# A change to a kernel

A Trainium2 kernel in raw Bass. Each change is traced through the code before it is run; then its result is given, and at the end why.

## The inputs

From the reference program:

~~~python
kernel_name = 'mk_xattn_ffn_d1_seqx_r4_17b2b6'
~~~

The reference program's inputs, by name, type and shape:

~~~text
x: float32 [1, 2048, 256]
ctx_1024: float32 [1, 1601, 256]
L0_xattn_w1: float32 [256, 1024]
L0_xattn_b1: float32 [1024]
L0_xattn_w2: float32 [1024, 256]
L0_xattn_b2: float32 [256]
L0_xattn_g1: float32 [256]
L0_xattn_beta1: float32 [256]
L0_xattn_g2: float32 [256]
L0_xattn_beta2: float32 [256]
L0_xattn_g3: float32 [256]
L0_xattn_beta3: float32 [256]
L0_ffn_wg: float32 [8, 256]
L0_ffn_w1: float32 [8, 512, 256]
L0_ffn_w3: float32 [8, 512, 256]
L0_ffn_w2: float32 [8, 256, 512]
~~~

## The kernel

This version passes the check below. Parts that the changes do not touch are left out, as marked.

~~~python
import numpy as np
import concourse.bass as bass
from concourse import mybir
from contextlib import ExitStack
F32, F16, U32, I32 = mybir.dt.float32, mybir.dt.float16, mybir.dt.uint32, mybir.dt.int32
ALU = mybir.AluOpType
ACT = mybir.ActivationFunctionType
X = mybir.AxisListType.X
P = 128
S, D = 2048, 256
L = 1601
DFF = 1024
NE, NI = 8, 512
# ... lines 14 to 18 left out
KF = DFF // P
KI = NI // P
CH = 4 * P
TB = 4
NB = NT // TB
def full_tiles(blocks):
    return -(-(blocks * TB * TOP * P - NE * (P - 1)) // P)
PHASES = ((NB - 2, 0, full_tiles(NB - 2)),
          (NB - 1, full_tiles(NB - 2), full_tiles(NB - 1)),
          (NB, full_tiles(NB - 1), (TOP * S + NE * (P - 1)) // P))
EPS = 1e-5
WS = 64.0
SM = float(D) ** -0.5
MASKED = -60000.0
GS = 1024.0
SELF_SHIFT = -6.0
NP = KD * 2 + KI * D // CH
NJ = (TOP * S + NE * (P - 1)) // P
# ... lines 37 to 44 stand in the diff
    with ExitStack() as ctx:
        def sb(name, shape, dt=F32):
            return ctx.enter_context(nc.sbuf_tensor(name, shape, dt))
        def sem(name):
            return ctx.enter_context(nc.semaphore(name))
        hrow = nc.dram_tensor("hrow", (S + SPARE * P, 2 * D), F16, kind="Internal").ap()
        ident = sb("ident", [P, P])
        ident16 = sb("ident16", [P, P], F16)
        mask = sb("mask", [P, P], F16)
        tri = sb("tri", [P, P], F16)
        ones = sb("ones", [P, P], F16)
        expo = sb("expo", [P, TB])
        bridge = sb("bridge", [P, 3])
# ... lines 58 to 66 left out
        b1c = sb("b1c", [P, KF])
        w1m = sb("w1m", [P, KD * DFF])
        w2s = sb("w2s", [P, 2, KF, D], F16)
# ... lines 70 to 125 left out
        shift = sb("shift", [P, 1])
# ... lines 127 to 182 left out
        past = q_home(1, 0, [P, PHASES[2][2] - PHASES[2][1], NE - 1])
        jump = q_home(1, (PHASES[2][2] - PHASES[2][1]) * (NE - 1), [P, PHASES[2][2] - PHASES[2][1], NE - 1])
# ... lines 185 to 189 left out
        before = inside(qst, 7 * NJ, [P, NJ], U32)
        tkey = inside(qst, 8 * NJ, [P, NJ])
        N2 = PHASES[2][2] - PHASES[2][1]
# ... lines 193 to 208 left out
        def pairs_of(p):
            return PHASES[p][0] * TB * TOP
        def hot_tiles(p):
            n = PHASES[p][2] - PHASES[p][1]
            return ph[:, 6144:6144 + pairs_of(p) * n].rearrange("p (k n) -> p k n", n=n)
        def spread(p):
            n = PHASES[p][2] - PHASES[p][1]
            home = ph[:, 6848:7424] if p < 2 else xin[:].rearrange("p q m d -> p (q m d)").bitcast(F16)
            return home[:, :pairs_of(p) * 3 * n].rearrange("p (k a n) -> p k a n", a=3, n=n)
        ps = [ctx.enter_context(nc.psum_tensor(f"ps{n}", [P, CH], F32)) for n in range(8)]
        C_CH = -(-L // CH)
        CW = [CH] * (C_CH - 1) + [L - CH * (C_CH - 1)]
        psT = ps[4:6]
        psO = ps[6:8]
        psQ = ps[2:4]
        acc = ps[4:8]
        p16 = probT[:, 1].rearrange("p a t c -> p (a t c)").rearrange("p (s a c) -> p s a c", s=4, a=2)
        names = """vec_in b1_in x_pair x_in0 x_in1 x_in2 x_in3 consts fill_made z_in0 z_in1 z_in2 z_in3 stage_in0 stage_in1 st_hi st_lo
# ... lines 227 to 230 left out
            f_ytr f_yhi f_ylo f_up f_hi f_lo f_dn f_down f_xb
            n_yb n_u n_stat n_agg n_var n_rstd n_nrm n_gam n_cen n_x1 x2_in0 x2_in1
            m_stat m_agg m_var m_rstd m_h m_hhi m_hlo h_t h_tr h_cp h_half r_logit r_lg r_rk r_used r_dl r_exp r_val r_cho r_rank r_run
            h_out x1_out fill_out r_count r_tab r_next r_made r_listed r_list chain links_p
# ... lines 235 to 257 left out
        for k in range(0, KF, 2):
# ... lines 259 to 272 left out
        def wait(eng, name, n):
            eng.wait_ge(sm[name], n)
# ... lines 275 to 327 left out
        def rest_load(sp, m):
# ... lines 329 to 331 left out
            elif 4 <= n < 6:
                wait(sp, "st_lo", G_FF + n - 5)
            else:
                for p in range(len(TURNS)):
                    sp.wait_ge(sm[f"c_t{n // 6}{p}"], 16 * (NT // 2))
                if n in SHARED:
                    wait(sp, "f_up", 3 * KF)
            place, name, _ = rest_place(m)
            sp.dma_start(place, expert_piece(rest[m])[0]).then_inc(sm[name], 16)
        def rest_hi(act_, m):
            piece = expert_piece(rest[m])
            place, name, count = rest_place(m)
            wait(act_, name, count)
            nc.scalar.activation(piece[2], place, ACT.Copy, scale=piece[4]).then_inc(sm["st_hi"], 1)
# ... lines 346 to 367 left out
        LAST_OF = [max(n for n, (j, _) in enumerate(GROUPS) if j == b) for b in range(NB)]
        def width_of(parts):
            return sum((TB - t0) * P for _, t0, _ in parts)
        L0_TRANS = {2: 1, 5: 2, 12: 3}
        L0_STATS = {2: 2, 9: 3}
        L0_NORM = {3: 2, 10: 3}
        L0_LOS = {2: 1, 5: 2, 12: 3}
        L0_VLO = {2: 1, 6: 2, 13: 3}
        S_ROWS = {LAST_OF[j] + LAG: j for j in range(NB - 1)}
        S_NORM = {LAST_OF[j] + LAG + 2: j for j in range(NB - 1)}
        FILL_AT = 8
        Q_AT = LAST_OF[2] + 3
        C_EARLY_AT = NG - 3
        SELF_PIECES = {7: 1}
        SELF_PIECES.update({s: 1 + s % 2 for s in range(14, 22)})
        SELF_PIECES.update({s: 2 - s % 2 for s in range(25, 33)})
        SELF_PIECES.update({s: 1 for s in range(33, NG)})
        assert sum(SELF_PIECES.values()) == N_SELF
# ... lines 386 to 393 stand in the diff
            return ps[2 - 2 * k] if u == NB - 1 else psT[k]
        def pv_sum(i):
            return ps[3][:, D:2 * D] if i == NT - 1 else psO[i % 2][:, :D]
        def q_cols(t):
            return psQ[t][:, P:P + D] if t < 2 else psT[0][:, :D]
        def psU(f):
            return ps[f % 3]
# ... lines 401 to 409 stand in the diff
            return (psO[1] if j == 2 else ps[spare(RANKS_AT) + 1])[:, :TB * NE]
        def count_cols(p):
            return (ps[3], psO[1], ps[spare(RANKS_AT)])[p][:, CH - NE:]
        def list_cols(p):
            bank = ps[3] if p == 0 else ps[spare([n for n in LISTS_AT if LISTS_AT[n] == p][0])]
            return bank[:, :3 * (PHASES[p][2] - PHASES[p][1])]
        def last_bank(a):
            return ps[2 - 2 * ((NJ - 1) % 2) + a][:].bitcast(F16)[:, :CH]
        def x_bank(n):
            if n < 2:
                return ps[2 - 2 * n][:, D:].bitcast(F16)
            return psT[n % 2][:, D:].bitcast(F16)
        block = ctx.enter_context(nc.Block())
# ... lines 423 to 437 left out
        def _(sp):
# ... lines 439 to 461 left out
            def turn(t, p):
# ... lines 463 to 467 left out
                elif t == 1:
# ... lines 469 to 507 left out
                        store_x1(sp, j, range(j * TB + 2 * (i - at), j * TB + 2 * (i - at) + 2))
            def act_turn(n):
                s = n % RING
                if n >= RING:
                    wait(sp, "e_down", n - RING + 1)
                wait(sp, "e_alo", n + 1)
                sp.dma_start_transpose(actT[:, s].rearrange("p a k c -> p (a k) c"),
                                       arow[:, s].rearrange("p a c -> p (a c)")).then_inc(sm[f"e_a{s}"], 16)
            loads(chunk_from(2), chunk_from(2) + len(CHUNK_PIECES[2]))
            for m in range(len(rest)):
                rest_load(sp, m)
            store_x1(sp, 2, range(2 * TB, 3 * TB))
            store_h(sp, 2)
# ... lines 521 to 527 stand in the diff
            for s in range(RING):
                wait(sp, f"e_add{s}", 16 * len(range(s, NJ, RING)))
        @block.gpsimd
        def _(pool):
            g = nc.gpsimd
            inc = lambda r: r.then_inc(sm["consts"], 1)
            inc(g.memset(ident[:], 0.0))
            inc(g.memset(ident16[:], 0.0))
            inc(g.memset(mask[:], 0.0))
            inc(g.memset(expo[:], -0.5))
            inc(g.memset(ones[:], 1.0))
            inc(g.memset(euler, float(np.e)))
            inc(g.memset(minus, -1.0))
            inc(g.memset(tri[:], 1.0))
            inc(g.memset(yvh[:, :, D:], 1.0))
            inc(g.memset(shift[:], SELF_SHIFT))
# ... lines 544 to 628 left out
            def rstd_of(pre, j):
                wait(pool, pre + "var", j + 1)
                g.tensor_tensor(rstd4[:], veps4[:], expo[:], ALU.pow).then_inc(sm[pre + "rstd"], 1)
            def out_scaled(j):
                rstd_of("n_", j)
# ... lines 634 to 668 left out
            def h_norm(j):
                rstd_of("m_", j)
                wait(pool, "m_rstd", j + 1)
                if j:
                    wait(pool, "r_logit", j)
                for m in range(TB):
                    g.tensor_scalar(h4[:, m, :], blk(j)[:, m, :], mv4[:, m, 0:1], rstd4[:, m:m + 1],
                                    ALU.subtract, ALU.mult).then_inc(sm["m_h"], 1)
            for i in range(NT):
# ... lines 678 to 689 left out
                if i - 3 in FIRST:
                    h_norm(FIRST[i - 3])
# ... lines 692 to 703 left out
            rstd_of("n_", 2)
            out_adds(2)
            def phase_of(n):
                return [p for p, (_, n0, n1) in enumerate(PHASES) if n0 <= n < n1][0]
            def rows_of(p):
                return PHASES[p][0] * TB * P if p < 2 else S + SPARE * P
            def gather(n):
                if n >= RING:
                    wait(pool, "e_xtr", n - RING + 1)
                p = phase_of(n)
                wait(pool, "h_out", 16 * PHASES[p][0])
                wait(pool, "x1_out", 16 * TB * min(NB - 1, PHASES[p][0]))
                wait(pool, "r_list", p + 1)
                g.indirect_dma_start(xg[:, n % RING, :], None, hrow[:rows_of(p), :],
                                     bass.IndirectOffsetOnAxis(ridx[:, n:n + 1], 0)).then_inc(sm[f"e_x{n % RING}"], 16)
            def add_done(n):
                wait(pool, f"e_add{n % RING}", 16 * (n // RING + 1))
            def add(n):
                p = phase_of(n)
                wait(pool, "x1_out", 16 * TB * PHASES[p][0])
                alone = n <= RING or n == PHASES[p][1]
# ... lines 725 to 730 left out
                if not alone:
                    if n == PHASES[p][1] + 1 or n == RING + 1:
                        wait(pool, "r_next", p + 1)
                    done = pool.value_load(before[0:1, n:n + 1], min_val=16, max_val=16 * NJ)
                    pool.wait_ge(sm[f"e_add{(n - 1) % RING}"], done)
                    if n % RING != 1:
                        pool.wait_ge(sm[f"e_add{(n - 2) % RING}"], done)
                    g.tensor_tensor(gap[:, n:n + 1], expo[:, 0:1], expo[:, 0:1], ALU.mult)
                wait(pool, "e_y", n + 1)
                g.indirect_dma_start(out[:rows_of(p), :], bass.IndirectOffsetOnAxis(ridx[:, n:n + 1], 0),
                                     ys[:, n % RING, :], None, compute_op=ALU.add
                                     ).then_inc(sm[f"e_add{n % RING}"], 16)
            gather(0)
            gather(1)
# ... lines 745 to 764 stand in the diff
        @block.scalar
        def _(act_):
            a = nc.scalar
            def copy(o, i):
                return a.activation(o, i, ACT.Copy)
            def l0_his(b):
                for k in range(KD):
                    wait(act_, "l0_tr", KD * b + k + 1)
                    copy(yT[:, 0, k, b * TB:(b + 1) * TB, :],
                         ps[2 + k][:].rearrange("p (m t) -> p m t", m=TB)).then_inc(sm["l0_hi"], 1)
                copy(yvh[:, b * TB:(b + 1) * TB, :D], y[:, b * TB:(b + 1) * TB, :]).then_inc(sm["l0_vhi"], 1)
            def c_exps(t, c):
                q, w = t % 2, CW[c]
                act_.wait_ge(sm["c_bias"], t + 1)
                a.activation(row_cols(q, 0, c), ps[c][:, :w], ACT.Exp, bias=nbias[:, q, :], scale=SM)
                a.activation(ps[c][:, :w], ps[c][:, :w], ACT.Exp, bias=nbias[:, q, :], scale=SM,
# ... lines 781 to 790 left out
            def s_exps(s):
                w = width_of(GROUPS[s][1])
                wait(act_, "s_scores", s + 1)
                a.activation(p16[:, s % 4, 0, :w], ps[s % 2][:, :w], ACT.Exp, bias=shift[:], scale=SM).then_inc(sm["s_exp"], 1)
                a.activation(ps[s % 2][:, :w], ps[s % 2][:, :w], ACT.Exp, bias=shift[:], scale=SM).then_inc(sm["s_exp"], 1)
# ... lines 796 to 829 left out
            def relu(u, f):
                n = u * KF + f
                wait(act_, "f_up", n + 1)
                if f >= 4:
                    wait(act_, "f_dn", (KF - 1) * u + f - 3)
# ... lines 835 to 837 left out
            def h_hi(j):
                wait(act_, "m_h", TB * (j + 1))
                if j:
                    wait(act_, "h_out", 16 * j)
                copy(hs[:, :, 0, :], h4).then_inc(sm["m_hhi"], 1)
            def h_copy(j, n):
                wait(act_, "h_tr", 2 * (j - 2) + n + 1)
                copy(hT[:, 2 * n:2 * n + 2].rearrange("p m a k c -> p (m a k c)"),
                     h_bank(j, n)[:].bitcast(F16)).then_inc(sm["h_cp"], 1)
# ... lines 847 to 852 left out
            def ffn(u):
                for f in range(KF):
# ... lines 855 to 859 left out
                    if u == 1 and f == 2:
                        h_hi(0)
                    if u == NB - 1 and f == 2:
                        out_scaled(2)
                    if u > 1:
                        for m in REST_AT[u].get(f, ()):
# ... lines 866 to 868 left out
                if i not in AFTER:
                    c_step(i)
                    continue
                u = AFTER[i]
                y_hi(u)
                for c in range(C_CH):
                    c_exps(i + 1, c)
                ffn(u)
                split_step(split_hi, act_, i + 1)
            h_hi(1)
            y_hi(2)
            for c in range(C_CH):
                c_exps(NT - 1, c)
# ... lines 882 to 888 stand in the diff
            def silu(n, q):
                act_.wait_ge(sm["e_up"], n + 1)
                a.activation(sil[:, q, :], ps[2 * q][:], ACT.Silu, scale=1.0 / WS).then_inc(sm["e_sil"], 1)
            def act_hi(n, s):
                act_.wait_ge(sm["e_act"], n + 1)
                if not (isinstance(n, int) and n < RING):
                    act_.wait_ge(sm[f"e_a{s}"], 4 * (n - s))
                copy(arow[:, s, 0, :], ps[2 * (s % 2) + 1][:]).then_inc(sm["e_ahi"], 1)
            def e_step(n, s, nxt=True):
                silu(n, s % 2)
                if nxt:
                    x_copy(n + 1, 1 - s % 2)
                act_hi(n, s)
            def weighted(n, s):
                act_.wait_ge(sm["e_down"], n + 1)
                wait(act_, "r_list", [p for p in range(3) if n >= PHASES[p][1]][-1] + 1)
                if n < RING:
                    wait(act_, "x1_out", 16 * TB * (NB - 2))
                else:
                    act_.wait_ge(sm[f"e_add{s}"], 4 * (n - s))
# ... lines 909 to 924 stand in the diff
                if n == H_AT - 1:
                    h_hi(NB - 1)
                act_hi(n, n % RING)
                if BEHIND <= n < ACT_END:
                    weighted(n - BEHIND, (n - BEHIND) % RING)
            for n in range(E_LOOP, NJ):
                e_step(n, n % RING, n + 1 < NJ)
            wait(act_, "e_ltr", 1)
            copy(actT[:, (NJ - 1) % RING, 0].rearrange("p k c -> p (k c)"),
                 last_bank(0)).then_inc(sm["e_lcp"], 1)
        @block.tensor
        def _(pe):
            t = nc.tensor
# ... lines 938 to 941 left out
            def l0_trans(b):
                if b:
                    wait(pe, "l0_lo", KD * b)
                for m in range(TB):
                    wait(pe, "l0_nrm", TB * b + m + 1)
                    for k in range(KD):
                        r = t.transpose(ps[2 + k][:, m * P:(m + 1) * P], y[:, b * TB + m, k * P:(k + 1) * P], ident[:])
# ... lines 949 to 959 left out
            def c_scores(t_, cs, first=False):
# ... lines 961 to 963 left out
                elif 0 in cs or first:
                    pe.wait_ge(sm["c_qlo"], 2 if first else t_ + 1)
                for c in cs:
                    if not first and t_ - 2 in FIRST:
                        u = FIRST[t_ - 2]
                        if c < 3:
                            wait(pe, "f_lo", KF * u + (7, 8, 6)[c])
                        elif u:
# ... lines 972 to 979 left out
                    for k in range(KD):
                        r = mm3(ps[c][:, :w], lambda a: qT[:, q, a, k, :],
                                lambda b: zTs[:, b, k, c * CH:c * CH + w], k == 0, k == KD - 1)
                    r.then_inc(sm["c_scores"], 1)
            def warm(n):
                for _ in range(n):
                    t.matmul(acc[0][:], ones[:], ones[:].unsqueeze(1).broadcast_to([P, TB, P]), start=True, stop=True)
            def first_scores():
                for n, (k, a, b) in enumerate(((0, 0, 0), (1, 0, 0), (0, 0, 1), (0, 1, 0), (1, 0, 1), (1, 1, 0))):
                    if n < 2:
                        wait(pe, "l0_hi", k + 1)
                    elif n in (2, 4):
                        wait(pe, "l0_lo", k + 1)
                    t.matmul(ps[0][:], yT[:, a, k, 0, :], yT[:, b, k, 0:TB, :], start=n == 0, stop=False)
                t.matmul(ps[0][:, :P], ident16[:], mask[:], start=False, stop=True).then_inc(sm["s_scores"], 1)
            def s_scores(s):
# ... lines 996 to 999 left out
                for n, (kt, t0, at) in enumerate(parts):
                    o = ps[s % 2][:, at:at + (TB - t0) * P]
# ... lines 1002 to 1005 left out
                    if diag:
                        r = t.matmul(ps[s % 2][:, at:at + P], ident16[:], mask[:], start=False, stop=True)
# ... lines 1008 to 1051 left out
            def c_pv(i):
# ... lines 1053 to 1055 left out
                elif i < NT - 1:
                    pe.wait_ge(sm["c_u"], i - 1)
                else:
                    pe.wait_ge(sm["c_lo"], C_CH * NT)
                    wait(pe, "r_lg", 2)
# ... lines 1061 to 1073 left out
            def y_trans(u):
# ... lines 1075 to 1077 left out
                elif u < NB - 1:
                    wait(pe, "n_u", TB * u)
                else:
                    wait(pe, "f_lo", KF * u - 1)
# ... lines 1082 to 1086 left out
            def up(u, f):
                n = u * KF + f
                if f == 0:
                    wait(pe, "f_ylo", KD * (u + 1))
                if f >= 3:
                    wait(pe, "f_lo", n - 2)
                elif u < NB - 1:
                    pe.wait_ge(sm["c_lo"], C_CH * (AFTER_OF[u] + 1) + f + 1)
                elif f < 2:
                    wait(pe, "f_lo", n - 1)
# ... lines 1097 to 1100 left out
            def down(u, f):
                g = u * KF + f
                if f == 0:
                    wait(pe, "f_ylo", KD * (u + 1))
                    if u < NB - 1:
                        pe.wait_ge(sm["c_u"], AFTER_OF[u] + 1)
                    else:
                        wait(pe, "n_u", TB * u)
                wait(pe, "f_lo", g + 1)
                for m in range(TB):
                    r = mm3(ps[4 + m][:, :D], lambda a: hidT[:, a, g % 4, m * P:(m + 1) * P],
                            lambda b: w2s[:, b, f, :], f == 0, f == KF - 1)
                    if f == KF - 1:
                        r.then_inc(sm["f_down"], 1)
                if f < KF - 1:
                    r.then_inc(sm["f_dn"], 1)
            def h_trans(j, half):
# ... lines 1118 to 1125 stand in the diff
                            c = (m * 2 * KD + a * KD + k) * P
                            r = t.transpose(h_bank(j, half)[:].bitcast(F16)[:, c:c + P],
                                            hs[:, 2 * half + m, a, k * P:(k + 1) * P], ident16[:])
                r.then_inc(sm["h_tr"], 1)
            def logits(j):
                if j < 2:
                    wait(pe, "h_t", 32 * (j + 1))
                    pe.wait_ge(sm["c_lo"], C_CH * (AFTER_OF[j + 1] + 2))
                else:
                    wait(pe, "h_cp", min(2 * (j - 1), 3))
                if j == NB - 1:
                    wait(pe, "h_half", 1)
                for m in range(TB):
                    for k in range(KD):
                        r = mm3(lg_cols(j)[:, m * NE:(m + 1) * NE], lambda a: hT[:, m, a, k, :],
                                lambda b: wgs[:, b, k, :], k == 0, k == KD - 1)
                r.then_inc(sm["r_logit"], 1)
            def ranks(j):
                wait(pe, "consts", 25)
                wait(pe, "r_cho", j + 1)
                if j:
                    wait(pe, "r_run", j)
                for m in range(TB):
                    n = j * TB + m
                    o = rk_cols(j)[:, m * NE:(m + 1) * NE]
                    r = t.matmul(o, tri[:], cho[:, n, :], start=True, stop=n == 0)
                    for b in range(m):
                        r = t.matmul(o, ones[:], cho[:, j * TB + b, :], start=False, stop=j == 0 and b == m - 1)
                    if j:
                        r = t.matmul(o, ones[:], run[:, j - 1, :], start=False, stop=True)
                r.then_inc(sm["r_rank"], 1)
            def counts(p):
                wait(pe, "r_run", PHASES[p][0])
                t.matmul(count_cols(p), ones[:], run[:, PHASES[p][0] - 1, :], start=True,
                         stop=True).then_inc(sm["r_count"], 1)
# ... lines 1161 to 1168 left out
            for i in range(NT - 2):
# ... lines 1170 to 1187 left out
                if u:
                    logits(u - 1)
# ... lines 1190 to 1196 left out
                if u:
                    ranks(u - 1)
# ... lines 1199 to 1207 left out
            logits(1)
# ... lines 1209 to 1214 left out
            ranks(1)
            counts(0)
# ... lines 1217 to 1231 left out
            def x_trans(n, s):
                pe.wait_ge(sm[f"e_x{s}"], 4 * (n - s) + 16)
                for b in range(2 * KD):
                    r = t.transpose(x_bank(n)[:, b * P:(b + 1) * P], xg[:, s, b * P:(b + 1) * P],
                                    ident16[:])
                r.then_inc(sm["e_xtr"], 1)
            expert = {}
            def expert_of(n):
                for p in range(1, 3):
                    if n == PHASES[p][1]:
                        wait(pe, "r_tab", p + 1)
                expert[n] = pe.value_load(tab[0:1, 0, n:n + 1], min_val=0, max_val=(NE - 1) * NP)
            def e_ups(n, q):
# ... lines 1245 to 1248 left out
                for h in range(2):
                    for k in range(KD):
                        r = mm3(ps[2 * q + h][:], lambda a: xT[:, q, a * KD + k, :],
# ... lines 1252 to 1255 left out
            def e_downs(n, s):
# ... lines 1257 to 1261 left out
                    wait(pe, "e_lcp", 2)
                if not (isinstance(n, int) and n < 2):
                    pe.wait_ge(sm["e_y"], n - 1)
                for k in range(KI):
                    r = mm3(psO[q][:, :D], lambda a: actT[:, s, a, k, :],
                            lambda b: ew[:, at + (2 * KD + k // 2), b, (k % 2) * D:(k % 2 + 1) * D],
                            k == 0, k == KI - 1)
                r.then_inc(sm["e_down"], 1)
            down(3, 2)
            up(3, 5)
            down(3, 3)
            up(3, 6)
            make_lists(0)
# ... lines 1275 to 1303 stand in the diff
            def routing_read(j):
                wait(pe, "r_rk", j + 1)
                wait(pe, "r_used", j - (NB - 3) + 1)
            def e_step(n, s, nxt=True, between=None, banks=None):
                q = s % 2
                if banks:
                    banks()
                e_ups(n, q)
                if between:
                    wait(pe, "e_alo", n)
                    between()
                if nxt:
# ... lines 1316 to 1323 stand in the diff
                h_trans(j, 0)
                h_trans(j, 1)
# ... lines 1326 to 1332 stand in the diff
                work[at] = lambda p=p: make_lists(p)
                read[at] = lambda p=p: wait(pe, "r_list", p + 1)
            for n in range(2, E_LOOP):
                e_step(n, n % RING, n > 2, work.get(n), read.get(n - 1))
            for n in range(E_LOOP, NJ - 1):
                e_step(n, n % RING)
            e_ups(NJ - 1, (NJ - 1) % 2)
            e_downs(NJ - 3, (NJ - 3) % RING)
            def last_turn():
                for a, done in enumerate(("e_ahi", "e_alo")):
                    wait(pe, done, NJ)
                    for k in range(KI):
                        r = t.transpose(last_bank(a)[:, k * P:(k + 1) * P],
# ... lines 1346 to 1351 left out
        def _(dve):
# ... lines 1353 to 1382 left out
            def l0_los(b):
                for k in range(KD):
                    wait(dve, "l0_hi", KD * b + k + 1)
                    v.tensor_tensor(yT[:, 1, k, b * TB:(b + 1) * TB, :],
                                    ps[2 + k][:].rearrange("p (m t) -> p m t", m=TB),
# ... lines 1388 to 1411 left out
            def maxes(pre, q, c, w, scores):
                dve.wait_ge(sm[pre + "scores"], scores)
                v.tensor_reduce(cmax[:, q, c:c + 1], ps[c][:, :w], X, ALU.max).then_inc(sm[pre + "cmax"], 1)
# ... lines 1415 to 1460 left out
            def s_los(s):
                w = width_of(GROUPS[s][1])
                wait(dve, "s_exp", 2 * (s + 1))
                v.tensor_tensor(p16[:, s % 4, 1, :w], ps[s % 2][:, :w], p16[:, s % 4, 0, :w],
# ... lines 1465 to 1523 left out
            def c_los(t, c):
                q, w = t % 2, CW[c]
                dve.wait_ge(sm["c_exp"], C_CH * t + c + 1)
                v.tensor_tensor(row_cols(q, 1, c), ps[c][:, :w], row_cols(q, 0, c),
# ... lines 1528 to 1587 left out
            def hid_lo(un, f):
                n = un * KF + f
                wait(dve, "f_hi", n + 1)
                v.tensor_tensor(hidT[:, 1, n % 4, :], psU(f)[:], hidT[:, 0, n % 4, :],
                                ALU.subtract).then_inc(sm["f_lo"], 1)
            def out_tile(j, m):
# ... lines 1594 to 1596 left out
                v.scalar_tensor_tensor(y[:, n, :], ps[4 + m][:, :D], 1.0 / WS, y[:, n, :],
# ... lines 1598 to 1602 left out
            def out_moments(j):
# ... lines 1604 to 1606 left out
                aggregate4("n_", j)
# ... lines 1608 to 1627 left out
            def h_norm(j):
                if j:
                    wait(dve, "r_logit", j)
                normalise4("m_", lambda m: y[:, j * TB + m, :], lambda m: h4[:, m, :], j, "m_h")
            def h_lo(j):
                wait(dve, "m_hhi", j + 1)
                v.tensor_tensor(hs[:, :, 1, :], h4, hs[:, :, 0, :], ALU.subtract).then_inc(sm["m_hlo"], 1)
            def choose_read(j):
                wait(dve, "r_logit", j + 1)
                if j:
                    dve.wait_ge(sm["c_scores"], C_CH * NT)
                else:
                    dve.wait_ge(sm["c_nrm"], AFTER_OF[1] + 1)
                v.tensor_scalar(logit(j).rearrange("p m e -> p (m e)"), lg_cols(j), 1.0 / WS, None,
                                ALU.mult).then_inc(sm["r_lg"], 1)
            def choose(j):
                wait(dve, "r_lg", j + 1)
                for m in range(TB):
                    r = v.max(top(j)[:, m, :], logit(j)[:, m, :])
                link(r)
                for m in range(TB):
                    r = v.max_index(topi(j)[:, m, :], top(j)[:, m, :], logit(j)[:, m, :])
                link(r)
                if j:
                    wait(dve, "r_exp", j)
                v.tensor_tensor(dl[:], top(j)[:, :, 1], top(j)[:, :, 0], ALU.subtract).then_inc(sm["r_dl"], 1)
                link(v.tensor_copy(topf[:], topi(j)[:, :, 0:TOP]))
                for c in range(TOP):
                    r = v.tensor_tensor(oh(j)[:, c], iota8[:].unsqueeze(1).broadcast_to([P, TB, NE]),
                                        topf[:, :, c].unsqueeze(2).broadcast_to([P, TB, NE]), ALU.is_equal)
                link(r)
                v.tensor_tensor(cho[:, j * TB:(j + 1) * TB, :], oh(j)[:, 0], oh(j)[:, 1], ALU.add).then_inc(sm["r_cho"], 1)
                wait(dve, "r_cho", j + 1)
                link(v.tensor_reduce(bsum, cho[:, j * TB:(j + 1) * TB, :].rearrange("p m e -> p e m"), X, ALU.add))
                if j:
                    v.tensor_tensor(run[:, j, :], run[:, j - 1, :], bsum, ALU.add).then_inc(sm["r_run"], 1)
                else:
                    v.tensor_copy(run[:, j, :], bsum).then_inc(sm["r_run"], 1)
            def place_read(j):
                wait(dve, "r_rank", j + 1)
                if 0 < j < NB - 1:
                    wait(dve, "r_count", j)
                v.tensor_tensor(slot(j), rk_cols(j).rearrange("p (m e) -> p m e", m=TB),
                                ebase[:].unsqueeze(1).broadcast_to([P, TB, NE]), ALU.add).then_inc(sm["r_rk"], 1)
            def place(j):
                wait(dve, "r_rk", j + 1)
                b = slice(j * TB, (j + 1) * TB)
                link(v.tensor_tensor(oh(j), oh(j), slot(j).unsqueeze(1).broadcast_to([P, TOP, TB, NE]), ALU.mult))
                link(v.tensor_reduce(slotf.rearrange("p m c -> p c m"), oh(j), X, ALU.add))
                link(v.tensor_copy(sloti, slotf))
                link(v.tensor_scalar(rowi, sloti, P - 1, None, ALU.bitwise_and))
                v.tensor_copy(places[:, b, :], rowi)
                link(v.tensor_tensor(keys[:, b, :], sloti, rowi, ALU.subtract))
# ... lines 1681 to 1687 left out
            def tiles_hot(p):
                _, n0, n1 = PHASES[p]
# ... lines 1690 to 1694 left out
            def spread_vals(p, which=range(3)):
                _, n0, n1 = PHASES[p]
                k, n = pairs_of(p), n1 - n0
                wait(dve, "r_val", PHASES[p][0])
                for a in which:
                    r = v.tensor_tensor(spread(p)[:, :, a, :], hot_tiles(p),
                                        vals[:, a].rearrange("p t c -> p (t c)")[:, :k].unsqueeze(2).broadcast_to([P, k, n]),
                                        ALU.mult)
                if which[-1] == 2:
                    r.then_inc(sm["r_made"], 1)
            def list_read(p):
                _, n0, n1 = PHASES[p]
                wait(dve, "r_listed", p + 1)
                o = list_cols(p).rearrange("p (a n) -> p a n", a=3)
                v.tensor_scalar(rgate[:, n0:n1], o[:, 1, :], 1.0 / (GS * WS), None, ALU.mult)
                if p < 2:
                    link(v.tensor_scalar(ridx[:, n0:n1], o[:, 0, :], -1.0, None, ALU.add))
                else:
                    link(v.scalar_tensor_tensor(padded, o[:, 0, :], 0.0, padi[:, :n1 - n0], ALU.is_equal, ALU.mult))
                    link(v.scalar_tensor_tensor(ridx[:, n0:n1], o[:, 0, :], -1.0, padded, ALU.add, ALU.add))
                v.scalar_tensor_tensor(rgate[:, n0:n1], o[:, 2, :], 1.0 / (GS * WS), rgate[:, n0:n1], ALU.mult,
                                       ALU.add).then_inc(sm["r_list"], 1)
            def table_counts(p):
                wait(dve, "r_count", p + 1)
                if p == 0:
                    for q in range(2):
                        dve.wait_ge(sm[f"c_q{q}"], 16 * ((NT - 5 + q) // 2 + 1))
                cut = cuts if p == 2 else cutf
                v.tensor_tensor(used, count_cols(p).unsqueeze(2).broadcast_to([P, NE, NT]),
                                cut[:].unsqueeze(1).broadcast_to([P, NE, NT]), ALU.is_gt).then_inc(sm["r_used"], 1)
            def table_starts(p):
                _, n0, n1 = PHASES[p]
# ... lines 1727 to 1738 left out
            def table_keys(p):
                _, n0, n1 = PHASES[p]
# ... lines 1741 to 1752 left out
            def table_experts(p):
                _, n0, n1 = PHASES[p]
                at = slice(n0, n1)
                link(v.tensor_reduce(tabf[:, 0, at], past[:, :n1 - n0, :], X, ALU.add))
                v.tensor_scalar(tab[:, 0, at], tabf[:, 0, at], float(NP), None, ALU.mult).then_inc(sm["r_tab"], 1)
            def table_rest(p):
                _, n0, n1 = PHASES[p]
                nj, n = n1 - n0, NE - 1
                link(v.tensor_tensor(differ[:, n0 + 1:n1], tabf[:, 0, n0 + 1:n1], tabf[:, 0, n0:n1 - 1], ALU.not_equal))
                v.scalar_tensor_tensor(before[:, n0 + 1:n1], differ[:, n0 + 1:n1], 16.0, adds[:, n0:n1 - 1],
                                       ALU.mult, ALU.add).then_inc(sm["r_next"], 1)
                if p < 2:
                    link(v.tensor_tensor(more[:], rem[:], icum[:], ALU.subtract))
                    link(v.tensor_scalar(more[:], more[:], float(nj), 0.0, ALU.add, ALU.max))
                    if p:
                        link(v.tensor_tensor(more[:], more[:], rem[:], ALU.min))
                        link(v.tensor_tensor(taken[:], taken[:], more[:], ALU.add))
                    else:
                        link(v.tensor_tensor(taken[:], more[:], rem[:], ALU.min))
                    link(v.scalar_tensor_tensor(more[:, :n], taken[:, 1:], float(BL), taken[:, :n], ALU.add,
                                                ALU.subtract))
# ... lines 1774 to 1777 left out
            def rest_los(un, f):
                for m in REST_AT[un].get(f, ()):
                    rest_lo(dve, m)
            for i in range(NT - 2):
# ... lines 1782 to 1791 left out
                hid_lo(un, 0)
# ... lines 1793 to 1797 left out
                hid_lo(un, 1)
                split_chunk(split_lo, dve, un, 1)
                hid_lo(un, 2)
                if un:
                    h_lo(un - 1)
                split_chunk(split_lo, dve, un, 2)
                for f in range(3, KF):
                    hid_lo(un, f)
                    split_chunk(split_lo, dve, un, f)
                    if un and f == 5:
                        choose_read(un - 1)
                        choose(un - 1)
                c_max(i + 2, q, 2)
                c_max(i + 2, q, 0)
                if un:
                    place_read(un - 1)
# ... lines 1814 to 1818 left out
                if un:
                    place(un - 1)
            h_lo(1)
# ... lines 1822 to 1827 left out
            hid_lo(2, 0)
# ... lines 1829 to 1833 left out
            hid_lo(2, 1)
            split_chunk(split_lo, dve, 2, 1)
            hid_lo(2, 2)
            choose_read(1)
            choose(1)
            hid_lo(2, 3)
            rows_hot(0)
            hid_lo(2, 4)
# ... lines 1842 to 1844 left out
            place_read(1)
            table_counts(0)
            place(1)
            hid_lo(2, 5)
            split_chunk(split_lo, dve, 2, 5)
            rest_los(2, 5)
            table_starts(0)
            hid_lo(2, 6)
            hid_lo(2, 7)
            rest_los(2, 6)
            y_lo(NB - 1)
            rest_los(2, 7)
# ... lines 1857 to 1859 left out
            hid_lo(3, 0)
# ... lines 1861 to 1863 left out
            hid_lo(3, 1)
            table_experts(0)
            rest_los(3, 0)
            hid_lo(3, 2)
            centre(2, range(TB))
            rows_hot(1)
            hid_lo(3, 3)
            tiles_hot(0)
            spread_vals(0)
            rest_los(3, 1)
            hid_lo(3, 4)
            rest_los(3, 2)
            rest_los(3, 3)
            hid_lo(3, 5)
# ... lines 1878 to 1897 stand in the diff
                                       ALU.mult).then_inc(sm["e_act"], 1)
            def act_lo(n, s):
                dve.wait_ge(sm["e_ahi"], n + 1)
                v.tensor_tensor(arow[:, s, 1, :], ps[2 * (s % 2) + 1][:], arow[:, s, 0, :],
                                ALU.subtract).then_inc(sm["e_alo"], 1)
            def weighted(n, s):
                dve.wait_ge(sm["e_down"], n + 1)
                if n == ACT_END - BEHIND:
                    wait(dve, "e_y", n)
                dve.wait_ge(sm[f"e_add{s}"], 4 * (n - s))
                v.tensor_scalar(ys[:, s, :], psO[s % 2][:, :D], rgate[:, n:n + 1], None,
                                ALU.mult).then_inc(sm["e_y"], 1)
            def e_step(n, s, out=None):
                o = n - BEHIND if out is None else out
                gated(n, s % 2)
# ... lines 1913 to 1940 stand in the diff
                                  h_bank(j, 1)[:].bitcast(F16)).then_inc(sm["h_half"], 1)
                if n == LOGITS_AT:
                    choose_read(j)
                if n == RANKS_AT:
                    place_read(j)
                    table_counts(2)
                if LISTS_AT.get(n) == 2:
                    list_read(2)
# ... lines 1949 to 1970 stand in the diff
                if n == RANKS_AT:
                    place(j)
                    table_starts(2)
                if n == RANKS_AT + 1:
                    table_keys(2)
# ... lines 1976 to 1985 stand in the diff
                e_step(n, n % RING)
            weighted(NJ - 4, (NJ - 4) % RING)
            e_step(NJ - 1, (NJ - 1) % RING, NJ - 3)
            wait(dve, "e_ltr", 2)
            v.tensor_copy(actT[:, (NJ - 1) % RING, 1].rearrange("p k c -> p (k c)"),
                          last_bank(1)).then_inc(sm["e_lcp"], 1)
            weighted(NJ - 2, (NJ - 2) % RING)
            weighted(NJ - 1, (NJ - 1) % RING)
def kernel(**inputs):
    import concourse.bacc as bacc
    from concourse.bass_utils import run_bass_kernel_spmd
    a = {k: np.asarray(v) for k, v in inputs.items()}
    f = "L0_xattn_"
# ... lines 1999 to 2002 left out
    arrays = {
# ... lines 2004 to 2010 left out
        "b1_in": a[f + "b1"].reshape(KF, P).T,
# ... lines 2012 to 2021 left out
~~~

## The check

Each version is built for the chip and then run in the instruction-level simulator with its race detector on. The run must end, and the outputs must be finite and agree with the reference within bounds. A version can fail by a data race, a semaphore race, a deadlock, NaN or inf, wrong values, a read of memory that it has not written, or a refusal by the build. The simulator fills memory that was never written with NaN and refuses most reads of bytes that still belong to an earlier tile. The race detector takes semaphore waits and drains, with what follows from them, as order. Queue order serves between TensorE's matmuls and transposes, except in the row-tile case below; on another engine it does not order a compute instruction's write after an earlier compute instruction's read, whatever the distance. It also counts as data races, when nothing orders them, two engines on one PSUM bank and 32-partition quadrant, reads included; two matmuls from different row tiles of one tiling mode into one bank and quadrant; and two Pool instructions in which different Q7 cores both read or both write the same 16 partitions, the cores being counted from each operand's start partition. A wait on an engine's compute instruction covers its earlier compute instructions. Most reads of SBUF or PSUM bytes last written under another tensor's name are refused, padding included.

## Change 1, to the kernel above

~~~diff
--- before.py
+++ after.py
@@ -37,8 +37,9 @@
 BL = NT
 PW = 832
 PARTS = ((0, 0), (0, 1), (1, 0))
-RING, AHEAD, BEHIND = 4, 6, 3
-LEAD = 2
+RING, AHEAD, BEHIND = 4, 8, 3
+GATHERS_FROM = {1: 4, 2: 11}
+MOST = 2
 SPARE = 4
 WARM, WARM_ON = 10, 3
 def xattn_ffn_moe(nc, x, z, zT, w1, w2, wgT, we, b1, rows, out):
@@ -386,8 +387,8 @@
         def pieces_at(s):
             n = sum(SELF_PIECES[b] for b in SELF_PIECES if b < s)
             return range(n, n + SELF_PIECES.get(s, 0))
-        H_AT, LOGITS_AT, RANKS_AT = 8, 9, 10
-        LISTS_AT = {5: 1, RANKS_AT + 4: 2}
+        H_AT, LOGITS_AT, RANKS_AT = 10, 11, 12
+        LISTS_AT = {7: 1, RANKS_AT + 3: 2}
         E_LOOP = 16
         ACT_END = 14
         def psY(u, k):
@@ -401,9 +402,11 @@
         def spare(n):
             return 2 - 2 * (n % 2)
         def h_bank(j, half):
-            return ps[3] if j == 2 else ps[spare(H_AT) + half]
+            return psO[half] if j == 2 else ps[spare(H_AT) + half]
         def lg_cols(j):
-            return ps[3][:, P:P + TB * NE] if j < NB - 1 else ps[spare(LOGITS_AT)][:, :TB * NE]
+            if j < 2:
+                return ps[3][:, P:P + TB * NE]
+            return (psO[0] if j == 2 else ps[spare(LOGITS_AT)])[:, :TB * NE]
         def rk_cols(j):
             if j < 2:
                 return ps[3][:, P + TB * NE:P + 2 * TB * NE]
@@ -521,7 +524,7 @@
             for n in range(NJ):
                 if n < NJ - 1:
                     act_turn(n)
-                if n == 6:
+                if n == 8:
                     store_x1(sp, NB - 1, range(NT - TB, NT))
                 if n == H_AT:
                     store_h(sp, NB - 1)
@@ -745,20 +748,22 @@
             rstd_of("m_", 2)
             gather(2)
             gather(3)
+            gather(4)
+            rstd_of("n_", NB - 1)
+            gather(5)
             gates(2)
             weigh(2)
-            gather(4)
-            rstd_of("n_", NB - 1)
-            issued = AHEAD - 1
+            issued = 6
             for n in range(NJ):
-                while issued < min(NJ, n + AHEAD + (LEAD if n > PHASES[2][1] - AHEAD + 1 else 0)):
-                    gather(issued)
-                    issued += 1
+                for _ in range(MOST):
+                    if n and issued < min(NJ, n + AHEAD) and n >= GATHERS_FROM.get(phase_of(issued), 0):
+                        gather(issued)
+                        issued += 1
                 if n:
                     add(n - 1)
-                if n == 3:
+                if n == 4:
                     rstd_of("m_", NB - 1)
-                if n == LOGITS_AT - 2:
+                if n == LOGITS_AT - 3:
                     gates(NB - 1)
                     weigh(NB - 1)
             add(NJ - 1)
@@ -882,7 +887,7 @@
             ffn(2)
             y_hi(NB - 1)
             ffn(NB - 1)
-            h_hi(2)
+            a.activation(shift[:], shift[:], ACT.Silu)
             def x_copy(n, q):
                 act_.wait_ge(sm["e_xtr"], n + 1)
                 copy(xT[:, q, :, :].rearrange("p b c -> p (b c)"), x_bank(n)).then_inc(sm["e_xcp"], 1)
@@ -909,16 +914,18 @@
                 a.activation(ys[:, s, :], psO[s % 2][:, :D], ACT.Copy, scale=rgate[:, n:n + 1]).then_inc(sm["e_y"], 1)
             x_copy(0, 0)
             x_copy(1, 1)
-            h_copy(2, 0)
-            h_copy(2, 1)
+            h_hi(2)
             silu(0, 0)
             x_copy(2, 0)
             act_hi(0, 0)
-            for n in range(1, E_LOOP):
+            silu(1, 1)
+            h_copy(2, 0)
+            act_hi(1, 1)
+            x_copy(3, 1)
+            h_copy(2, 1)
+            for n in range(2, E_LOOP):
                 silu(n, n % 2)
-                if n == 1:
-                    x_copy(3, 1)
-                elif n > 2:
+                if n > 2:
                     x_copy(n + 1, 1 - n % 2)
                 if n == H_AT:
                     h_copy(NB - 1, 0)
@@ -1118,8 +1125,6 @@
                 wait(pe, "m_hlo", j + 1)
                 if j < NB - 1:
                     pe.wait_ge(sm["c_lo"], C_CH * NT)
-                if half and j < NB - 1:
-                    wait(pe, "h_cp", 1)
                 for m in range(2):
                     for a in range(2):
                         for k in range(KD):
@@ -1275,29 +1280,25 @@
             down(3, 4)
             up(3, 7)
             down(3, 5)
-            wait(pe, "f_lo", KF * NB - 2)
-            x_trans(0, 0)
-            wait(pe, "r_list", 1)
             down(3, 6)
-            wait(pe, "f_lo", KF * NB - 1)
-            x_trans(1, 1)
             wait(pe, "r_tab", 1)
             expert_of(0)
             down(3, 7)
-            h_trans(2, 0)
-            h_trans(2, 1)
+            wait(pe, "f_lo", KF * NB - 2)
+            x_trans(0, 0)
+            wait(pe, "f_lo", KF * NB - 1)
+            x_trans(1, 1)
             wait(pe, "f_lo", KF * NB)
             wait(pe, "st_lo", G_FF + len(rest))
             wait(pe, "e_xcp", 2)
             e_ups(0, 0)
-            logits(2)
             wait(pe, "n_u", NT)
             x_trans(2, 2)
-            wait(pe, "r_lg", NB - 1)
+            wait(pe, "r_list", 1)
             e_ups(1, 1)
+            h_trans(2, 0)
+            h_trans(2, 1)
             x_trans(3, 3)
-            ranks(2)
-            counts(1)
             def halves_read():
                 wait(pe, "h_cp", 3)
                 wait(pe, "h_half", 1)
@@ -1316,8 +1317,13 @@
                     x_trans(n + 1, (s + 1) % RING)
                 if n == BEHIND + 1:
                     routing_read(2)
+                if n == BEHIND:
+                    wait(pe, "r_lg", NB - 1)
                 if n >= BEHIND:
                     e_downs(n - BEHIND, (n - BEHIND) % RING)
+                if n == BEHIND:
+                    ranks(2)
+                    counts(1)
                 if n == NJ - 2:
                     e_downs(NJ - 4, (NJ - 4) % RING)
             def h_pair(j):
@@ -1326,7 +1332,7 @@
             def routed(j):
                 ranks(j)
                 counts(j - (NB - 3))
-            work = {H_AT: lambda: h_pair(NB - 1), LOGITS_AT: lambda: logits(NB - 1), RANKS_AT: lambda: routed(NB - 1)}
+            work = {2: lambda: logits(2), H_AT: lambda: h_pair(NB - 1), LOGITS_AT: lambda: logits(NB - 1), RANKS_AT: lambda: routed(NB - 1)}
             read = {H_AT: lambda: halves_read(), LOGITS_AT: lambda: wait(pe, "r_lg", NB),
                     RANKS_AT: lambda: routing_read(NB - 1)}
             for at, p in LISTS_AT.items():
@@ -1878,20 +1884,18 @@
             list_read(0)
             rest_los(3, 4)
             hid_lo(3, 6)
+            rest_los(3, 5)
+            hid_lo(3, 7)
             for m in range(TB):
                 x1_stats(2, m)
             x1_aggr(2)
-            rest_los(3, 5)
-            hid_lo(3, 7)
             rest_los(3, 6)
-            h_norm(2)
             rest_los(3, 7)
-            h_lo(2)
-            table_rest(0)
             for m in range(TB):
                 out_tile(NB - 1, m)
-            choose_read(2)
-            choose(2)
+            h_norm(2)
+            table_rest(0)
+            h_lo(2)
             def gated(n, q):
                 dve.wait_ge(sm["e_sil"], n + 1)
                 v.scalar_tensor_tensor(ps[2 * q + 1][:], ps[2 * q + 1][:], 1.0 / WS, sil[:, q, :], ALU.mult,
@@ -1913,28 +1917,31 @@
                 weighted(o, o % RING)
                 act_lo(n, s)
             j = NB - 1
+            gated(0, 0)
+            act_lo(0, 0)
+            gated(1, 1)
             for m in range(TB):
                 out_stats(j, m)
-            gated(0, 0)
+            act_lo(1, 1)
             out_moments(j)
-            act_lo(0, 0)
-            gated(1, 1)
-            place_read(2)
-            table_counts(1)
-            act_lo(1, 1)
-            place(2)
             for n in range(2, E_LOOP):
                 gated(n, n % 2)
                 if n == 2:
+                    choose_read(2)
+                    choose(2)
+                if n == 3:
+                    place_read(2)
+                    table_counts(1)
+                if n == 4:
                     table_starts(1)
-                if n == 3:
+                if n == 5:
                     rows_hot(2)
-                if n == 4:
+                if n == 6:
                     centre(j, (0, 1))
+                if LISTS_AT.get(n) == 1:
+                    list_read(1)
                 if n == H_AT - 1:
                     h_lo(j)
-                if LISTS_AT.get(n) == 1:
-                    list_read(1)
                 if n == H_AT:
                     wait(dve, "h_tr", 4)
                     v.tensor_copy(hT[:, 2:4].rearrange("p m a k c -> p (m a k c)"),
@@ -1949,22 +1956,23 @@
                 if n >= ACT_END:
                     weighted(n - BEHIND, (n - BEHIND) % RING)
                 act_lo(n, n % RING)
-                if n == 2:
+                if n == 3:
+                    place(2)
+                if n == 4:
                     table_keys(1)
-                if n == 3:
+                if n == 5:
                     tiles_hot(1)
                     spread_vals(1)
-                if n == 4:
+                if n == 6:
                     centre(j, (2, 3))
-                if n == 5:
+                    table_experts(1)
+                if n == 7:
                     first_out(j)
                     for m in range(TB):
                         x1_stats(j, m)
                     x1_aggr(j)
-                if n == 6:
-                    table_experts(1)
+                if n == 8:
                     h_norm(j)
-                if n == H_AT - 1:
                     table_rest(1)
                 if n == LOGITS_AT:
                     choose(j)
@@ -1976,10 +1984,8 @@
                     rows_hot(j)
                 if n == RANKS_AT + 2:
                     tiles_hot(2)
-                    spread_vals(2, (0,))
+                    spread_vals(2)
                 if n == RANKS_AT + 3:
-                    spread_vals(2, (1, 2))
-                if n == RANKS_AT + 4:
                     table_experts(2)
                     table_rest(2)
             for n in range(E_LOOP, NJ - 1):
~~~

### Trace

1. The diff, in order.
 - Constants: AHEAD 8, GATHERS_FROM, MOST; LEAD removed. H_AT, LOGITS_AT and RANKS_AT become 10, 11, 12. LISTS_AT becomes {7: 1, 15: 2}. E_LOOP stays 16.
 - Banks: `h_bank(2, half)` moves from ps[3] to ps[6]/ps[7], and `lg_cols(2)` to ps[6].
 - SP: the last x1 store moves to n == 8.
 - Pool: gathers 4 and 5 precede `gates(2)`; the issue loop is paced by phase; the m_rstd and gates slots shift.
 - ACT: a Silu in place on `shift`; `h_hi(2)` and the h_copy calls move.
 - PE: the `h_cp` wait in h_trans is removed; tile-0/1 transposes, logits(2), ranks(2), counts(1) move; the `r_list` 1 wait moves.
 - DVE: h_norm, h_lo, choose, place and the table work of phases 1 and 2 move; spread_vals(2) becomes one call.

2. Sizes. The visible constants (S = 2048, P = 128, TB = 4) with 16 tiles, NB = 4 and TOP = 2 give full_tiles(2) = 9, full_tiles(3) = 17, NJ = 39. The phases are tiles 0-8, 9-16 and 17-38.

3. Does the in-place Silu spoil a bias? `shift` is read only by printed `s_exps`. ACT is past ffn(NB - 1) by then, and DVE's `wait(dve, "s_exp", 2 * (s + 1))` starts the chain that returns to ACT through f_up. `shift` has one value per partition in SBUF, which is legal on ScalarE. No later printed read uses it.

4. Are ps[6] and ps[7] free for h_trans(2)? They held down(3), read by out_tile(3, m). PE passes `wait(pe, "n_u", NT)` before h_trans. Halves 0 and 1 have separate banks, so the removed `h_cp` 1 wait guarded nothing here. logits(2) waits `min(2 * (j - 1), 3)` = 2 on h_cp, so both ACT reads precede it. e_downs(0) writes ps[6] after `wait(pe, "r_lg", NB - 1)`. ranks(2) and counts(1) use ps[7], and e_downs(1) at n = 4 follows routing_read(2), which waits r_rk 3 and r_used 2. Every handover has a wait.

5. The early tiles. x_trans(0) writes ps[2] after f_lo 30 (f = 5, ps[2]); x_trans(1) writes ps[0] after f_lo 31 (f = 6). e_ups(0, 0) follows f_lo 32 and e_xcp 2. e_ups(1, 1) writes ps[3], where list_cols(0) lay; `wait(pe, "r_list", 1)` now stands just before it. That wait also covers DVE's earlier read of count_cols(0).

6. Does the opening deadlock? Pool needs r_tab-independent gathers 0 and 1, then m_var 3, which DVE gives before h_norm(2). h_lo(2) needs h_hi(2), which ACT reaches after e_xtr 2. ACT's `h_copy(2, 0)` after silu(1) needs h_tr 1, issued after e_ups(1, 1). Pool then waits in gates(2) for choose(2) at DVE n = 2. By then gathers 0-5 are issued, and PE's logits(2) in step 2 needs e_alo 2 and h_cp 2. DVE n = 3 waits r_rank 3; PE reaches ranks(2) after x_trans(4), whose gather is already out. The order is acyclic on the printed waits.

7. Pool pacing. n = 1 issues 6, 7; n = 2 issues 8; n = 3 none; n = 4 issues 9, 10; n = 5 issues 11, 12; n = 6 to 9 issue 13 to 16; n = 10 none; n = 11 issues 17, 18. Gather 9 waits r_list 2 from DVE n = 7, which needs tiles up to 7, issued. ACT's weighted(4) at n = 7 needs add(0), issued at Pool n = 1. Pool n = 4 then waits m_var 4 from the end of DVE n = 7; reachable. Pool n = 8 waits choose(3) at DVE n = 11; gathers through 15 and adds through 7 are out, while ACT's weighted(8) needs only add(4). Pool n = 11 waits r_list 3 from DVE n = 15; x_trans(16) in PE step 15 has its gather from Pool n = 9. No cycle.

8. Parity of the spare banks. spare(10) = 2, spare(11) = 0, spare(12) = 2, spare(7) = 0 keep their old parity. H_AT, LOGITS_AT, RANKS_AT and 7 each have a `read` entry run by the next step of the first loop. The second list changes parity: old step 14 gave ps[2]; new step 15 gives `2 - 2 * (15 % 2)` = 0, so list_cols(2) is ps[0][:, :66]. Step 15 itself uses q = 1, ps[2] and ps[3], so writing is safe.

9. Who protects ps[0] until DVE has read the list? `read[at] = lambda p=p: wait(pe, "r_list", p + 1)` sets read[15]. It is passed as `read.get(n - 1)`, so it would be due at n = 16. The loop carrying it is `for n in range(2, E_LOOP)`, and E_LOOP is 16, so its last n is 15 with read.get(14) = None. Step 16 runs from `for n in range(E_LOOP, NJ - 1): e_step(n, n % RING)`, with banks None. The old list at 14 was read-guarded by n = 15; the new one has no such guard.

10. Can another wait order it? e_step(16) begins with e_ups(16, 0), which writes ps[0] and ps[1]. Before it PE runs make_lists(2), x_trans(16) and e_downs(12).
 - x_trans(16) waits a gather issued at Pool n = 9, before r_list 3.
 - e_downs(12) waits e_y 11, that is weighted(10) on ACT.
 - x_copy(16) on ACT at n = 15 follows silu(15), needing e_ups(15) and e_xtr 17, nothing of DVE's step 15.
 - Reuse of ps[0] after tile 14 needs e_alo 15, act_lo(14), which precedes list_read(2) in DVE order.
 gather(17) does wait r_list 3, but x_trans(17) comes after e_ups(16).

11. One left-out possibility: lines 1245-1248 and 1252-1255 of e_ups. If expert_of(17) were called at the head of e_ups(16), its r_tab 3 wait would cover list_read(2), since table_experts(2) ends DVE n = 15. Called with tile 16, or after the matmuls, it covers nothing. Those lines are not visible, and no printed line supplies the order.

12. Consequence. TensorE writes ps[0] in all quadrants while VectorE may still read `o[:, 0, :]`, `o[:, 1, :]` and `o[:, 2, :]` of that bank. The Trainium skill's PSUM page says two engines on one bank and quadrant collide and must be semaphore-guarded by bank and quadrant. The detector needs only the missing order.

13. Remaining places. spread_vals(2) fills 32*3*22 = 2112 fp16 in `xin`, the same total as the split calls; hot_tiles(2) uses 704, ending at 6848, clear of spread(1). h_hi(3) rewrites `hs` after h_copy(2, 1) waited h_tr 2, and itself waits h_out 48. These hold.

14. Weighing. Deadlock and early bank reuse close on named waits. The ps[0] handover from list_read(2) to e_ups(16) has lost its wait by falling on E_LOOP. The forecast is a data race there, with the left-out lines of e_ups as the only escape.

Verdict before the run: it fails with a data race (chance of passing: 34 in 100).

### Result

The version failed with a data race.

~~~text
PsumBankConflict: PSUM bank conflict (core 0): PE WRITE(ps0) and the earlier DVE READ(ps0) both use PSUM bank 0, partitions 0-31, and nothing orders them: the earlier instruction is DVE instruction #873 and engine PE is only synchronized with DVE instructions through #868.
Prior Instruction I-13360 : DVE TensorScalarPtr wait:S[chain]>=91 out=[dt.float32@qst_set+212:[[512, 128], [1, 22]]] in=[dt.float32@ps0_set+44:[[512, 128], [1, 22]], 0.0000152587890625, dt.float32@qst_set+212:[[512, 128], [1, 22]]] op0=AluOpType.mult reverse0=False op1=AluOpType.add reverse1=False apply_transpose=False is_tensor_scalar_addr=False is_scalar_tensor_tensor=True is_tensor_tensor_scan=False negate_second_output=False  update:S[r_list]++1
Current Instruction I-8084 :  PE Matmult out=[dt.float32@ps0_set:[[512, 128], [1, 512]]] in=[dt.float16@arena_set:R[PE_tmp_8082][[49152, 128], [1, 512]], dt.float16@probT_set+4096:[[8192, 128], [1, 128]]] start_tensor_calc=True stop_tensor_calc=False tile_size=(128, 128) tile_position=(0, 0) 
~~~

## Trying a fix

Steps 9 and 10 found this. PE's write of ps0 is e_ups(16); DVE #873, which updates r_list, is the last read in list_read(2), while PE knows DVE only through #868. The repair must run read[15] before step 16, so the second PE loop passes it on.

~~~diff
--- before.py
+++ after.py
@@ -1342,5 +1342,5 @@
                 e_step(n, n % RING, n > 2, work.get(n), read.get(n - 1))
             for n in range(E_LOOP, NJ - 1):
-                e_step(n, n % RING)
+                e_step(n, n % RING, banks=read.get(n - 1))
             e_ups(NJ - 1, (NJ - 1) % 2)
             e_downs(NJ - 3, (NJ - 3) % RING)
~~~

At n = 16 PE waits r_list 3 before e_ups(16), and that count follows all reads of ps[0] in list_read(2). For later n the table gives None. DVE reaches list_read(2) after gated(15) and needs make_lists(2) from PE step 15, so no cycle arises on printed waits. The risk is a second fault behind the first, in the later Pool pacing or the left-out lines; it weighs less than the closed order. Chance of passing: 80 in 100.

The patched version passed the check.

The run confirms that passing `read[15]` to step 16 gives the missing order, and the check ends clean; the patched version was not run on a chip. It cures the fault. The cost is the overlap of `e_ups(16)` with `list_read(2)`, which the shared bank forbids anyway. No part of the change is undone. A direct `wait(pe, "r_list", 3)` after the first PE loop would serve as well.

## Why change 1 failed

The rule that decides is on the Trainium skill's PSUM page: two engines on one bank and quadrant need a semaphore between them. In the original kernel list 2 stood at tile 14, and its `r_list` wait ran at tile 15, inside the guarded loop. The page measures collisions with wrong reads and status 1004, and a matmul landing first would overwrite the list. A chip is exposed too; whether the accesses overlap there is not run.

The trace in hindsight. The forecast was right, and by the real cause. Step 9 decided it, step 8 supplied the bank, and step 10 ruled out the other waits.

Step 11 is false in one detail: "table_experts(2) ends DVE n = 15". `table_rest(2)` follows it in that turn; r_tab 3 would still have covered the list read. Step 11 also left open an escape through left-out lines of `e_ups`; the message closes it, since it finds nothing that orders the two accesses.

The patched version passed, so no second fault stood behind the first under this check.

To carry over. When a handover is moved to a later step and its guard is looked up by step number, check that the step which should run the guard still lies inside the loop that passes it. Recompute the parity of the bank as well.
